# A change to a kernel

A Trainium2 kernel in raw Bass. Each change is traced through the code before it is run; then its result is given, and at the end why.

## The kernel

This version passes the check below. Parts that the changes do not touch are left out, as marked.

~~~python
from contextlib import ExitStack
import concourse.bass as bass
from concourse import mybir
F32 = mybir.dt.float32
BF16 = mybir.dt.bfloat16
I32 = mybir.dt.int32
I16 = mybir.dt.int16
ALU = mybir.AluOpType
ACT = mybir.ActivationFunctionType
AX = mybir.AxisListType
P = 128
N = 6250
D = 256
DC = D // P
HEADS, HD = 8, 32
E = 206250
NB = 50
FULL = N // P
TAIL = N - FULL * P
ET = -(-E // P)
ETAIL = E - (ET - 1) * P
CH = 16
CI = 104
NI = CH * CI
# ... lines 25 to 37 stand in the diff
        self.keep = ExitStack()
        self.taken = []
    def sem(self, name):
        self.taken.append(self.nc.alloc_semaphore(name=name))
        return self.taken[-1]
# ... lines 43 to 47 left out
def chained(engine, sem, start=0):
    count = [start]
    def link(instruction):
        count[0] += 1
        instruction.then_inc(sem, 1)
        engine.wait_ge(sem, count[0])
    return link
# ... lines 55 to 69 left out
def layernorm_stats(nc, st, name, x, stats, mean, rstd, tmp, inner=None):
    inner_done = st.sem(f"{name}_inner_done")
    stat_done = st.sem(f"{name}_stat_done")
    chain = st.sem(f"{name}_chain")
# ... lines 74 to 102 left out
        def _(act):
            act.wait_ge(var_ready, 1)
            nc.scalar.activation(tmp[:], rstd[:], ACT.Sqrt).then_inc(root_ready, 1)
def load_x(nc, st, name, x_dram, x):
    zeroed = st.sem(f"{name}_zeroed")
    loaded = st.sem(f"{name}_loaded")
    with nc.Block() as block:
        @block.vector
        def _(dve):
            nc.vector.memset(x[:, FULL:NB, :], 0.0).then_inc(zeroed, 1)
        @block.sync
        def _(sp):
            sp.dma_start(x[:, 0:FULL, :], x_dram[0:FULL * P, :].rearrange("(b p) d -> p b d", p=P)).then_inc(loaded, 16)
            sp.wait_ge(zeroed, 1)
            sp.dma_start(x[0:TAIL, FULL, :], x_dram[FULL * P:N, :]).then_inc(loaded, 16)
            sp.wait_ge(loaded, 32)
def project_qkv(nc, st, x, mean, rstd, ident, ones, weights, biases, q_all, kv_dram):
    with ExitStack() as ctx:
# ... lines 121 to 125 left out
        pt = ctx.enter_context(nc.psum_tensor("qkv_pt", [P, 2, 512], F32))
        pq = ctx.enter_context(nc.psum_tensor("qkv_pq", [P, 2, 512], F32))
# ... lines 128 to 135 left out
        stored = [st.sem(f"qkv_stored{k}") for k in range(2)]
        with nc.Block() as block:
# ... lines 138 to 185 left out
            def _(act):
                with act.Fori(0, NB // 2) as h:
                    b = h * 2
                    for k in range(2):
                        act.wait_ge(xt_psum, b + k + 1)
                        act.wait_ge(products, b)
                        nc.scalar.copy(xt[:, k, :], pt[:, k, 0:D]).then_inc(xt_ready, 1)
# ... lines 193 to 211 stand in the diff
        behind = sb("behind", [P, NB])
        many = sb("many", [P, FULL + 1])
# ... lines 214 to 220 left out
        table = sb("table", [P, IG, FULL + 1])
        got_row = sb("got_row", [P, IG, P], I32)
        got_col = sb("got_col", [P, IG, P], I32)
        rowf = sb("rowf", [P, IG, P])
        key = sb("key", [P, IG, P], I16)
# ... lines 226 to 234 stand in the diff
        counts_done = st.sem("it_counts_done")
        summed = st.sem("it_summed")
# ... lines 237 to 241 left out
        stored = st.sem("it_stored")
        NBLK = FULL + 1
# ... lines 244 to 269 stand in the diff
                        nc.gpsimd.indirect_dma_start(got[:, g, :], None, scratch[name],
                                                     bass.IndirectOffsetOnAxis(ap=tile_int[:, g:g + 1], axis=0)).then_inc(gathered, 16)
# ... lines 272 to 278 stand in the diff
                        pe.wait_ge(turned_out, n - 1)
                    of = rowf if n % 2 == 0 else colf
                    nc.tensor.transpose(turned[:, n % 2, 0:P], of[:, n // 2, :], ident[:]).then_inc(turned_ready, 1)
            @block.vector
# ... lines 283 to 295 stand in the diff
                link(nc.vector.tensor_scalar(behind[:], total[:, 0:NB], float(P - 1), None, ALU.add))
# ... lines 297 to 308 left out
                wide = [P, IG, NBLK]
# ... lines 310 to 330 left out
                for n in range(2 * IG):
# ... lines 332 to 343 stand in the diff
        kg = sb("kg", [P, RING, QUAD, D])
        index = sb("index", [P, RING, QUAD], I32)
# ... lines 346 to 351 stand in the diff
        index_ready = st.sem("sc_index_ready")
        hot_ready = st.sem("sc_hot_ready")
        hot_turned = st.sem("sc_hot_turned")
        hot_t_ready = st.sem("sc_hot_t_ready")
# ... lines 356 to 361 stand in the diff
            def _(pool):
                nc.gpsimd.memset(col[:, NI:NI + QUAD], 0).then_inc(index_ready, 1)
                nc.gpsimd.tensor_copy(index[:, 0, :], col[:, 0:QUAD]).then_inc(index_ready, 1)
                with pool.Fori(0, QUADS // RING) as s:
                    for u in range(RING):
# ... lines 367 to 369 left out
                        nc.gpsimd.tensor_copy(index[:, (u + 1) % RING, :],
                                              col[:, bass.ds((q + 1) * QUAD, QUAD)]).then_inc(index_ready, 1)
# ... lines 372 to 376 left out
            def _(pe):
                def turn(u):
# ... lines 379 to 384 stand in the diff
                    for u in range(2):
                        q = s * 2 + u
                        blk = load_blocks(nc, item_block, q, mybir.EngineType.PE)
                        pe.wait_ge(hot_t_ready, q + 1)
                        for half in range(2):
                            pe.wait_ge(product_ready, q * 2 + half + 1)
# ... lines 391 to 394 left out
                            last.then_inc(q_expanded, 1)
# ... lines 396 to 401 stand in the diff
                    nc.scalar.copy(hot_t[:, u, :, :].rearrange("p j n -> p (j n)"), pt[:, u, 0:QUAD * P]).then_inc(hot_t_ready, 1)
# ... lines 403 to 411 left out
            def _(dve):
                def one_hots(q, u):
                    for j in range(QUAD):
                        last = nc.vector.tensor_scalar(hot[:, u, j, :], iota_free[:], rel[:, bass.ds(q * QUAD + j, 1)], None, ALU.is_equal)
# ... lines 416 to 427 stand in the diff
                            for j in (2 * half, 2 * half + 1):
                                dve.wait_ge(gathered[v * QUAD + j], s * 16 + 16)
                            dve.wait_ge(reduced, q * 2 + half + 1)
                            nc.vector.tensor_tensor(product[:, pair, :].rearrange("p j d -> p (j d)"),
                                                    kg[:, v, pair, :].rearrange("p j d -> p (j d)"),
                                                    pq[:, u, half, :], ALU.mult).then_inc(product_ready, 1)
                            dve.wait_ge(product_ready, q * 2 + half + 5)
                            nc.vector.tensor_reduce(
# ... lines 436 to 441 stand in the diff
    keys_flat = keys.rearrange("i e -> (i e)")
    GROUPS = CI // QUAD
    with ExitStack() as ctx:
        def sb(name, shape, dt=F32):
            return ctx.enter_context(nc.sbuf_tensor(f"sm_{name}", shape, dt))
# ... lines 447 to 459 left out
        turned = ctx.enter_context(nc.psum_tensor("sm_turned", [P, 2, 512], F32))
# ... lines 461 to 464 left out
        chain = st.sem("sm_chain")
# ... lines 466 to 559 left out
def aggregate(nc, st, probs, v_dram, rel, col, item_block, iota_free, acc):
    with ExitStack() as ctx:
        def sb(name, shape, dt=F32):
            return ctx.enter_context(nc.sbuf_tensor(f"ag_{name}", shape, dt))
# ... lines 564 to 566 left out
        weighted = sb("weighted", [P, 2, QUAD, AW])
        sums = ctx.enter_context(nc.psum_tensor("ag_sums", [P, 2, QUAD, 512], F32))
# ... lines 569 to 572 left out
        weighted_ready = st.sem("ag_weighted_ready")
        summed = st.sem("ag_summed")
        added = st.sem("ag_added")
        QUADS = NI // QUAD
        with nc.Block() as block:
# ... lines 578 to 593 left out
            def _(act):
                with act.Fori(0, QUADS // 2) as s:
                    for u in range(2):
                        q = s * 2 + u
                        act.wait_ge(added, q * 4)
                        nc.scalar.copy(weighted[:, u, :, D:D + HEADS], probs[:, bass.ds(q * QUAD, QUAD), :]).then_inc(p_ready, 1)
# ... lines 600 to 613 left out
            def _(dve):
                def weigh(q, v, s):
# ... lines 616 to 619 left out
                    for half in range(2):
                        pair = slice(2 * half, 2 * half + 2)
                        for j in (2 * half, 2 * half + 1):
                            dve.wait_ge(gathered[v * QUAD + j], s * 16 + 16)
                        nc.vector.tensor_tensor(
# ... lines 625 to 627 left out
                            ALU.mult).then_inc(weighted_ready, 1)
                def add(q, v):
                    u = v % 2
                    blk = load_blocks(nc, item_block, q, mybir.EngineType.DVE)
                    for j in range(QUAD):
                        dve.wait_ge(summed, q * 2 + j // 2 + 1)
                        dve.wait_ge(added, q * 4 + j + 4)
# ... lines 635 to 641 stand in the diff
                        q = s * RING + v
# ... lines 643 to 649 left out
def attention_output(nc, st, acc, x, wo, bo, ident, ones):
    with ExitStack() as ctx:
# ... lines 652 to 654 left out
        rows = ctx.enter_context(nc.sbuf_tensor("ao_rows", [P, 2, D], F32))
        turned = ctx.enter_context(nc.sbuf_tensor("ao_turned", [P, 2, D], F32))
        pt = ctx.enter_context(nc.psum_tensor("ao_pt", [P, 2, 512], F32))
        po = ctx.enter_context(nc.psum_tensor("ao_po", [P, 2, 512], F32))
        w_loaded = st.sem("ao_w_loaded")
        chain = st.sem("ao_chain")
# ... lines 661 to 667 left out
            def _(sp):
                sp.dma_start(w[:], wo.rearrange("(c p) n -> p c n", p=P)).then_inc(w_loaded, 16)
                sp.dma_start(bias[:], bo.rearrange("(a n) -> a n", a=1)).then_inc(w_loaded, 16)
# ... lines 671 to 689 left out
            def _(act):
                with act.Fori(0, NB // 2) as h:
                    b = h * 2
                    for k in range(2):
                        act.wait_ge(po_ready, b)
                        act.wait_ge(pt_ready, b + k + 1)
                        nc.scalar.copy(turned[:, k, :], pt[:, k, 0:D]).then_inc(turned_ready, 1)
# ... lines 697 to 713 left out
def turn(nc, st, name, x, affine, xt, ident, scale=None, shift=None):
    with ExitStack() as ctx:
        rows = ctx.enter_context(nc.sbuf_tensor(f"{name}_rows", [P, 2, D], F32))
        pt = ctx.enter_context(nc.psum_tensor(f"{name}_pt", [P, 2, 512], F32))
# ... lines 718 to 767 left out
        def sb(name, shape, dt=F32):
            return ctx.enter_context(nc.sbuf_tensor(f"ro_{name}", shape, dt))
# ... lines 770 to 777 left out
        pt = ctx.enter_context(nc.psum_tensor("ro_pt", [P, 2, 512], F32))
        loaded = st.sem("ro_loaded")
        product = st.sem("ro_product")
# ... lines 781 to 783 left out
        chain = st.sem("ro_chain")
# ... lines 785 to 789 left out
            def _(sp):
                sp.dma_start(w[:], wr.rearrange("(c p) e -> p c e", p=P)).then_inc(loaded, 16)
                sp.dma_start(bias[:], br.rearrange("(e a) -> e a", a=1)).then_inc(loaded, 16)
# ... lines 793 to 856 left out
        def sb(what, shape, dt=F32):
            return ctx.enter_context(nc.sbuf_tensor(f"{name}_{what}", shape, dt))
# ... lines 859 to 861 left out
        both = sb("both", [P, NB, EX])
# ... lines 863 to 865 left out
        count = sb("count", [P, EX])
# ... lines 867 to 872 left out
        table = sb("table", [1, listed, EX])
# ... lines 874 to 876 left out
        chain = st.sem(f"{name}_chain")
        masks_ready = st.sem(f"{name}_masks_ready")
        summed = st.sem(f"{name}_summed")
        with nc.Block() as block:
            @block.gpsimd
            def _(pool):
                nc.gpsimd.iota(node[:], pattern=[[P, NB]], base=0, channel_multiplier=1,
                               allow_small_or_imprecise_dtypes=True).then_inc(made, 1)
                nc.gpsimd.iota(tile_no[:], pattern=[[1, listed]], base=0, channel_multiplier=0,
                               allow_small_or_imprecise_dtypes=True).then_inc(made, 1)
            @block.tensor
            def _(pe):
                pe.wait_ge(masks_ready, 1)
                flat = both[:].rearrange("p b e -> p (b e)")
                nc.tensor.matmul(ps[:, 0, 0:NB * EX], ones[:], flat, start=True, stop=True)
                nc.tensor.matmul(ps[:, 1, 0:NB * EX], before[:], flat, start=True, stop=True).then_inc(summed, 1)
# ... lines 893 to 937 left out
        zero = ctx.enter_context(nc.sbuf_tensor(f"{name}_zero", [P, D], F32))
        made = st.sem(f"{name}_made")
        stored = st.sem(f"{name}_stored")
        with nc.Block() as block:
            @block.vector
            def _(dve):
                nc.vector.memset(zero[:], 0.0).then_inc(made, 1)
            @block.sync
            def _(sp):
                sp.wait_ge(made, 1)
                sp.dma_start(rows_dram.rearrange("(t p) d -> p t d", p=P),
                             zero[:].unsqueeze(1).to_broadcast([P, blocks, D])).then_inc(stored, 16)
                sp.wait_ge(stored, 16)
def scatter_rows(nc, st, name, x, affine, scatter, rows_dram):
    picks = len(scatter)
    steps = len(affine)
    RS = 7
    assert NX % RS == 0
    with ExitStack() as ctx:
        rows = ctx.enter_context(nc.sbuf_tensor(f"{name}_rows", [P, RS, D], F32))
# ... lines 958 to 1009 left out
def gather_rows(nc, st, name, y_dram, gather, shares, x):
    picks = len(gather)
    RD = 6
# ... lines 1013 to 1015 left out
        rows = ctx.enter_context(nc.sbuf_tensor(f"{name}_rows", [P, RD, picks, D], F32))
# ... lines 1017 to 1069 left out
def mixture_tiles(nc, st, rows_dram, y_dram, expert_of, w1, b1, w2, b2, gamma, beta, ident):
    H = w1.shape[2]
    HC = H // P
    with ExitStack() as ctx:
        def sb(name, shape, dt=F32):
            return ctx.enter_context(nc.sbuf_tensor(f"mx_{name}", shape, dt))
# ... lines 1076 to 1079 left out
        rows = sb("rows", [P, 4, D])
        xt = sb("xt", [P, 2, D])
        raw = sb("raw", [P, 2, H])
# ... lines 1083 to 1087 left out
        pt = ctx.enter_context(nc.psum_tensor("mx_pt", [P, 2, 512], F32))
        py = ctx.enter_context(nc.psum_tensor("mx_py", [P, 2, 512], F32))
        loaded = st.sem("mx_loaded")
# ... lines 1091 to 1257 left out
def load_experts(nc, expert_of, tile, engine, many=1):
    _, values = nc.values_load_multi_w_load_instructions(
        expert_of[0:1, bass.ds(tile, many)], engines=[engine], min_val=0, max_val=EX - 1,
        skip_runtime_bounds_check_because="slots caps the experts' numbers at EX - 1")
    return values
def gate_and_values(nc, st, xt, w1, b1, w2, b2, gcn_w, h_dram, ident, gate, h):
    R = w1.shape[1]
    assert R == P
    with ExitStack() as ctx:
        def sb(name, shape, dt=F32):
            return ctx.enter_context(nc.sbuf_tensor(f"ga_{name}", shape, dt))
        w1_sb, w2_sb, gw = sb("w1", [P, DC, R]), sb("w2", [R, D]), sb("gw", [P, DC])
        b1_sb, b2_sb = sb("b1", [P, 1]), sb("b2", [P, DC])
        total = sb("total", [P, DC])
# ... lines 1272 to 1277 left out
        loaded = st.sem("ga_loaded")
        product = st.sem("ga_product")
# ... lines 1280 to 1282 left out
        chain = st.sem("ga_chain")
# ... lines 1284 to 1346 left out
def graph_values(nc, st, h, degree, dis, g, g_dram, ident):
    with ExitStack() as ctx:
        g_rows = ctx.enter_context(nc.sbuf_tensor("gv_rows", [NB, P], F32))
        root = ctx.enter_context(nc.sbuf_tensor("gv_root", [P, NB], F32))
        pt = ctx.enter_context(nc.psum_tensor("gv_pt", [P, 512], F32))
        chain = st.sem("gv_chain")
# ... lines 1353 to 1355 left out
        turned = st.sem("gv_turned")
        rows_ready = st.sem("gv_rows_ready")
        stored = st.sem("gv_stored")
        with nc.Block() as block:
# ... lines 1360 to 1369 left out
            def _(act):
                act.wait_ge(more, 1)
                nc.scalar.activation(root[:], dis[:], ACT.Sqrt).then_inc(rooted, 1)
            @block.tensor
            def _(pe):
                pe.wait_ge(g_ready, 1)
                nc.tensor.transpose(pt[0:NB, 0:P], g[:], ident[:]).then_inc(turned, 1)
            @block.sync
            def _(sp):
                sp.wait_ge(rows_ready, 1)
                sp.dma_start(g_dram.rearrange("(b n) a -> b (n a)", b=NB), g_rows[:]).then_inc(stored, 16)
                sp.wait_ge(stored, 16)
# ... lines 1382 to 1452 stand in the diff
        chain = st.sem(f"{name}_chain")
        with nc.Block() as block:
            @block.vector
            def _(dve):
                link = chained(dve, chain)
                link(nc.vector.tensor_copy(whole[:], col[:, 0:NI]))
                link(nc.vector.tensor_scalar(high[:], col[:, 0:NI], 7, None, ALU.arith_shift_right))
# ... lines 1460 to 1465 stand in the diff
            return ctx.enter_context(nc.sbuf_tensor(f"gu_{name}", shape, dt))
# ... lines 1467 to 1469 left out
        rows = sb("rows", [P, 2, D])
        factor = sb("factor", [P, 2, D])
        loaded = st.sem("gu_loaded")
        chain = st.sem("gu_chain")
# ... lines 1474 to 1479 left out
            def _(sp):
                sp.dma_start(bias[:], gcn_b.rearrange("(a n) -> a n", a=1).to_broadcast([P, 1])).then_inc(loaded, 16)
# ... lines 1482 to 1511 left out
        def sb(name, shape, dt=F32):
            return ctx.enter_context(nc.sbuf_tensor(f"r1_{name}", shape, dt))
# ... lines 1514 to 1521 left out
        loaded = st.sem("r1_loaded")
# ... lines 1523 to 1527 left out
        chain = st.sem("r1_chain")
# ... lines 1529 to 1533 left out
            def _(sp):
                sp.dma_start(wg_sb[:], wg.rearrange("(c p) e -> p c e", p=P)).then_inc(loaded, 16)
                sp.dma_start(bg_sb[:], bg.rearrange("(a e) -> a e", a=1)).then_inc(loaded, 16)
# ... lines 1537 to 1600 left out
        def sb(name, shape, dt=F32):
            return ctx.enter_context(nc.sbuf_tensor(f"rt_{name}", shape, dt))
        wd_sb = sb("wd", [P, EX, HC, D])
        bd_sb = sb("bd", [P, EX, D])
        rows = sb("rows", [P, 2, 2, D])
# ... lines 1606 to 1610 left out
        py = ctx.enter_context(nc.psum_tensor("rt_py", [P, 2, 2, 512], F32))
        loaded = st.sem("rt_loaded")
        came = [st.sem(f"rt_came{u}") for u in range(2)]
        turned = st.sem("rt_turned")
# ... lines 1615 to 1686 left out
            def _(act):
                act.sem_inc(h_ready, 2)
                with act.Fori(0, STEPS) as s:
                    for hc in range(HC):
                        act.wait_ge(h_used, s * HC + hc + 1)
                        act.wait_ge(h_product, s * HC + hc + 1)
                        nc.scalar.activation(hidden[:, hc, :], ph[:, hc % 2, 0:2 * P], ACT.Gelu, bias=b1_sb[:, hc:hc + 1]).then_inc(h_ready, 1)
# ... lines 1694 to 1725 left out
        def _(sp):
            for to, of in pairs:
                sp.dma_start(to, of).then_inc(moved, 16)
            sp.wait_ge(moved, 16 * len(pairs))
def load_columns(nc, st, name, pairs):
    moved = st.sem(f"{name}_moved")
    with nc.Block() as block:
        @block.sync
        def _(sp):
            for to, of in pairs:
                sp.dma_start(to, of.rearrange("(c p) -> p c", p=P), allow_slow_non_contiguous=True).then_inc(moved, 16)
            sp.wait_ge(moved, 16 * len(pairs))
def build(nc, a, out):
    st = Stage(nc)
    keep = st.keep
# ... lines 1741 to 1747 stand in the diff
    h_dram, g_dram = dram("h_values", (NB * P, 1)), dram("g_values", (NB * P, 1))
    def sb(ctx, name, shape, dt=F32):
        return ctx.enter_context(nc.sbuf_tensor(name, shape, dt))
    ident, before = sb(keep, "ident", [P, P]), sb(keep, "before", [P, P])
    iota_free, iota_part = sb(keep, "iota_free", [P, P]), sb(keep, "iota_part", [P, 1])
    ones, order = sb(keep, "ones", [P, P]), sb(keep, "order", [P, EX])
# ... lines 1754 to 1756 left out
    degree = sb(keep, "degree", [P, NB])
    constants(nc, st, ident, before, iota_free, iota_part, ones, order)
# ... lines 1759 to 1765 stand in the diff
        with ExitStack() as queries:
            q_all = sb(queries, "q_all", [P, NB, D])
            with ExitStack() as nodes:
                x = sb(nodes, "x_first", [P, NB, D])
                load_x(nc, st, "x_first", a["x"], x)
# ... lines 1771 to 1785 stand in the diff
        x_dram = dram("x_between", (P, NB, D))
        move(nc, st, "x_out", [(x_dram, x[:])])
    st.hand_back()
    with ExitStack() as ctx:
# ... lines 1790 to 1815 left out
        with ExitStack() as gnn:
            gate = sb(gnn, "gate", [P, D])
            h, dis, g = sb(gnn, "h", [P, NB]), sb(gnn, "dis", [P, NB]), sb(gnn, "g", [P, NB])
            sums = sb(gnn, "neighbour_sums", [P, NB])
# ... lines 1820 to 1824 left out
                                a["L1_gnn_gcn_w"], h_dram, ident, gate, h)
# ... lines 1826 to 1839 stand in the diff
            hidden_channels = a["L1_ffn_W1"].shape[1]
            rows_dram, y_dram = dram("routed_rows", ((T2 + 1) * P, D)), dram("routed_y", (T2 * P, D))
# ... lines 1842 to 1876 left out
~~~

## The check

Each version is built for the chip and then run in the instruction-level simulator with its race detector on. The run must end, and the outputs must be finite and agree with the reference within bounds. A version can fail by a data race, a semaphore race, a deadlock, NaN or inf, wrong values, a read of memory that it has not written, or a refusal by the build. The simulator fills memory that was never written with NaN and refuses most reads of bytes that still belong to an earlier tile.

## Change 1, to the kernel above

~~~diff
--- before.py
+++ after.py
@@ -25,13 +25,18 @@
 IG = NI // P
 assert NI >= ET + FULL + 1
 PAD_ROW = 8192
+RP = 125
+SL = 2048
+KEY_EXPONENT = 0x30000000
+assert P * SL >= ET * P
 BIG = 1.0e38
 CL = CI * P
 EPS = 1e-5
 EX = 8
 QUAD = 4
+GROUP = 16
 RING = 4
-AW = D + HEADS + 1
+AW = D + HEADS
 class Stage:
     def __init__(self, nc):
         self.nc = nc
@@ -193,19 +198,124 @@
                     for k in range(2):
                         act.wait_ge(products, b + k + 1)
                         nc.scalar.activation(q_all[:, bass.ds(b + k, 1), :].rearrange("p a d -> p (a d)"), pq[:, k, 0:D], ACT.Copy, scale=float(HD) ** -0.5).then_inc(q_out, 1)
-def item_tables(nc, st, row_in, col_in, scratch, ident, ones, rel, col):
-    RP = 125
+def sort_edges(nc, st, src, dst, scratch, rowf, ident, iota_part):
     RE = E // RP
-    assert RP * RE == E
+    assert RP * RE == E and N <= 1 << 13
+    CHUNKS = SL // P
+    with ExitStack() as ctx:
+        def sb(name, shape, dt=F32):
+            return ctx.enter_context(nc.sbuf_tensor(f"so_{name}", shape, dt))
+        raw = [sb("raw_src", [P, SL], I32), sb("raw_dst", [P, SL], I32)]
+        keys = [sb("keys0", [P, SL]), sb("keys1", [P, SL])]
+        part_int = sb("part_int", [P, 1], I32)
+        bits = sb("bits", [P, 8], I32)
+        sign = sb("sign", [P, 8])
+        change = sb("change", [P, 8])
+        turned = ctx.enter_context(nc.psum_tensor("so_turned", [P, SL], F32))
+        padded = st.sem("so_padded")
+        loaded = st.sem("so_loaded")
+        chain = st.sem("so_chain")
+        exchanged = st.sem("so_exchanged")
+        to_turn = st.sem("so_to_turn")
+        half_turned = st.sem("so_half_turned")
+        half_out = st.sem("so_half_out")
+        decoded = st.sem("so_decoded")
+        stored = st.sem("so_stored")
+        MERGES = 7
+        buffers = []
+        with nc.Block() as block:
+            @block.sync
+            def _(sp):
+                sp.wait_ge(padded, 2)
+                sp.dma_start(raw[0][0:RP, 0:RE], src.rearrange("(p e) -> p e", p=RP)).then_inc(loaded, 16)
+                sp.dma_start(raw[1][0:RP, 0:RE], dst.rearrange("(p e) -> p e", p=RP)).then_inc(loaded, 16)
+                sp.wait_ge(decoded, 1)
+                for of, name in zip(raw, ("rows", "cols")):
+                    sp.dma_start(scratch[name].rearrange("t e -> (t e)").rearrange("(p f) -> p f", p=P), of[:]).then_inc(stored, 16)
+                sp.wait_ge(stored, 32)
+            @block.vector
+            def _(dve):
+                link = chained(dve, chain)
+                nc.vector.memset(raw[0][:], PAD_ROW - 1).then_inc(padded, 1)
+                nc.vector.memset(raw[1][:], 0).then_inc(padded, 1)
+                link(nc.vector.tensor_copy(part_int[:], iota_part[:]))
+                link(nc.vector.memset(bits[:], 0))
+                for n in range(MERGES):
+                    link(nc.vector.tensor_scalar(bits[:, n:n + 1], part_int[:], n, 1, ALU.arith_shift_right, ALU.bitwise_and))
+                link(nc.vector.tensor_copy(sign[:], bits[:]))
+                link(nc.vector.tensor_scalar(sign[:], sign[:], -2.0, 1.0, ALU.mult, ALU.add))
+                link(nc.vector.tensor_tensor(change[:, 1:8], sign[:, 1:8], sign[:, 0:7], ALU.mult))
+                dve.wait_ge(loaded, 32)
+                link(nc.vector.tensor_scalar(raw[0][:], raw[0][:], 13, KEY_EXPONENT, ALU.logical_shift_left, ALU.bitwise_or))
+                link(nc.vector.tensor_tensor(raw[0][:], raw[0][:], raw[1][:], ALU.bitwise_or))
+                link(nc.vector.tensor_scalar(keys[0][:], raw[0][:].bitcast(F32), sign[:, 0:1], None, ALU.mult))
+                state = {"at": 0, "done": 0, "turns": 0}
+                def exchange(half, mirrored=False):
+                    if state["done"]:
+                        dve.wait_ge(exchanged, state["done"])
+                    of, to = (k[:].rearrange("p (n two h) -> p n two h", two=2, h=half)
+                              for k in (keys[state["at"]], keys[1 - state["at"]]))
+                    high = slice(None, None, -1) if mirrored else slice(None)
+                    pair = of[:, :, 0, :], of[:, :, 1, high]
+                    nc.vector.tensor_tensor(to[:, :, 0, :], *pair, ALU.min).then_inc(exchanged, 1)
+                    nc.vector.tensor_tensor(to[:, :, 1, high], *pair, ALU.max).then_inc(exchanged, 1)
+                    state["done"] += 2
+                    state["at"] = 1 - state["at"]
+                def turn_keys():
+                    dve.sem_inc(to_turn, 1)
+                    state["turns"] += 1
+                    dve.wait_ge(half_turned, 2 * state["turns"] - 1)
+                    to = keys[1 - state["at"]]
+                    nc.vector.tensor_copy(to[:, 0:SL // 2], turned[:, 0:SL // 2]).then_inc(half_out, 1)
+                    dve.wait_ge(half_out, 2 * state["turns"])
+                    buffers.append(state["at"])
+                    state["at"] = 1 - state["at"]
+                half = 1
+                while half < SL:
+                    exchange(half, mirrored=True)
+                    finer = half // 2
+                    while finer:
+                        exchange(finer)
+                        finer //= 2
+                    half *= 2
+                for n in range(1, MERGES + 1):
+                    dve.wait_ge(exchanged, state["done"])
+                    link(nc.vector.tensor_scalar(keys[1 - state["at"]][:], keys[state["at"]][:], change[:, n:n + 1], None, ALU.mult))
+                    state["at"] = 1 - state["at"]
+                    turn_keys()
+                    for m in range(n - 1, -1, -1):
+                        exchange(1 << m)
+                    dve.wait_ge(exchanged, state["done"])
+                    turn_keys()
+                    half = SL // 2
+                    while half:
+                        exchange(half)
+                        half //= 2
+                dve.wait_ge(exchanged, state["done"])
+                final = keys[state["at"]][:].bitcast(I32)
+                link(nc.vector.tensor_scalar(raw[0][:], final, 13, (1 << 13) - 1, ALU.arith_shift_right, ALU.bitwise_and))
+                link(nc.vector.tensor_copy(rowf[:], raw[0][:]))
+                nc.vector.tensor_scalar(raw[1][:], final, (1 << 13) - 1, None, ALU.bitwise_and).then_inc(decoded, 1)
+            @block.tensor
+            def _(pe):
+                for n, at in enumerate(buffers):
+                    pe.wait_ge(to_turn, n + 1)
+                    for c in range(CHUNKS):
+                        last = nc.tensor.transpose(turned[:, c * P:(c + 1) * P], keys[at][:, c * P:(c + 1) * P], ident[:])
+                        if c % (CHUNKS // 2) == CHUNKS // 2 - 1:
+                            last.then_inc(half_turned, 1)
+            @block.scalar
+            def _(act):
+                for n, at in enumerate(buffers):
+                    act.wait_ge(half_turned, 2 * n + 2)
+                    nc.scalar.copy(keys[1 - at][:, SL // 2:SL], turned[:, SL // 2:SL]).then_inc(half_out, 1)
+def item_tables(nc, st, rows, scratch, ident, ones, rel, col):
     with ExitStack() as ctx:
         def sb(name, shape, dt=F32):
             return ctx.enter_context(nc.sbuf_tensor(f"it_{name}", shape, dt))
-        raw = sb("raw", [RP, RE], I32)
-        rows = sb("rows", [RP, RE])
-        below = sb("below", [RP, RE])
+        below = sb("below", [P, 2, SL])
         bound = sb("bound", [P, NB])
         count = sb("count", [P, NB])
-        padding = sb("padding", [1, 2 * P], I32)
         ptr = sb("ptr", [P, NB], I32)
         up = sb("up", [P, NB], I32)
         first = sb("first", [P, NB])
@@ -226,9 +336,6 @@
         colf = sb("colf", [P, IG, P])
         total = ctx.enter_context(nc.psum_tensor("it_total", [P, 512], F32))
         turned = ctx.enter_context(nc.psum_tensor("it_turned", [P, 2, 512], F32))
-        loaded = st.sem("it_loaded")
-        pad_made = st.sem("it_pad_made")
-        padded = st.sem("it_padded")
         made = st.sem("it_made")
         counted = st.sem("it_counted")
         chain = st.sem("it_chain")
@@ -244,26 +351,16 @@
         with nc.Block() as block:
             @block.sync
             def _(sp):
-                sp.dma_start(raw[:], row_in.rearrange("(p e) -> p e", p=RP)).then_inc(loaded, 16)
-                for n, (src, dst) in enumerate(((row_in, scratch["rows"]), (col_in, scratch["cols"]))):
-                    flat = dst.rearrange("t e -> (t e)")
-                    sp.dma_start(flat[0:E].rearrange("(a e) -> a e", a=50), src.rearrange("(a e) -> a e", a=50)).then_inc(padded, 16)
-                    if n == 0:
-                        sp.wait_ge(pad_made, 2)
-                    sp.dma_start(dst[ET - 1:ET, ETAIL:P], padding[0:1, n * P + ETAIL:(n + 1) * P]).then_inc(padded, 16)
                 sp.wait_ge(tables_ready, 1)
                 sp.dma_start(scratch["item_block"].rearrange("(g p) -> p g", p=P), block_int[:], allow_slow_non_contiguous=True).then_inc(stored, 16)
                 sp.dma_start(scratch["keys"].rearrange("(g p) e -> p g e", p=P), key[:]).then_inc(stored, 16)
                 sp.wait_ge(stored, 32)
             @block.gpsimd
             def _(pool):
-                nc.gpsimd.memset(padding[0:1, 0:P], PAD_ROW - 1).then_inc(pad_made, 1)
-                nc.gpsimd.memset(padding[0:1, P:2 * P], 0).then_inc(pad_made, 1)
                 nc.gpsimd.iota(bound[:], pattern=[[P, NB]], base=0, channel_multiplier=0,
                                allow_small_or_imprecise_dtypes=True).then_inc(made, 1)
                 nc.gpsimd.iota(item[:], pattern=[[P, IG]], base=0, channel_multiplier=1,
                                allow_small_or_imprecise_dtypes=True).then_inc(made, 1)
-                pool.wait_ge(padded, 64)
                 pool.wait_ge(tiles_ready, 1)
                 for g in range(IG):
                     for got, name in ((got_row, "rows"), (got_col, "cols")):
@@ -272,7 +369,7 @@
             @block.tensor
             def _(pe):
                 pe.wait_ge(counts_done, 1)
-                nc.tensor.matmul(total[:, 0:NB], ones[0:RP, :], count[0:RP, :], start=True, stop=True).then_inc(summed, 1)
+                nc.tensor.matmul(total[:, 0:NB], ones[:], count[:], start=True, stop=True).then_inc(summed, 1)
                 pe.wait_ge(tables_ready, 1)
                 for n in range(2 * IG):
                     if n >= 2:
@@ -283,13 +380,16 @@
             def _(dve):
                 link = chained(dve, chain)
                 dve.wait_ge(made, 2)
-                dve.wait_ge(loaded, 16)
-                link(nc.vector.tensor_copy(rows[:], raw[:]))
-                with dve.Fori(0, NB) as b:
-                    nc.vector.tensor_scalar(below[:], rows[:], bound[0:RP, bass.ds(b, 1)], None, ALU.is_lt).then_inc(counted, 1)
-                    dve.wait_ge(counted, 2 * b + 1)
-                    nc.vector.tensor_reduce(count[0:RP, bass.ds(b, 1)], below[:], AX.X, ALU.add).then_inc(counted, 1)
-                    dve.wait_ge(counted, 2 * b + 2)
+                for k in range(2):
+                    nc.vector.tensor_scalar(below[:, k, :], rows[:], bound[:, k:k + 1], None, ALU.is_lt,
+                                            ALU.add, accum_out=count[:, k:k + 1]).then_inc(counted, 1)
+                with dve.Fori(1, NB // 2) as h:
+                    for k in range(2):
+                        b = h * 2 + k
+                        dve.wait_ge(counted, b - 1)
+                        nc.vector.tensor_scalar(below[:, k, :], rows[:], bound[:, bass.ds(b, 1)], None, ALU.is_lt,
+                                                ALU.add, accum_out=count[:, bass.ds(b, 1)]).then_inc(counted, 1)
+                dve.wait_ge(counted, NB)
                 nc.vector.memset(many[:], 0.0).then_inc(counts_done, 1)
                 dve.wait_ge(summed, 1)
                 link(nc.vector.tensor_copy(ptr[:], total[:, 0:NB]))
@@ -332,12 +432,12 @@
                     dve.wait_ge(turned_ready, n + 1)
                     to = rel if n % 2 == 0 else col
                     nc.vector.tensor_copy(to[:, (n // 2) * P:(n // 2 + 1) * P], turned[:, n % 2, 0:P]).then_inc(turned_out, 1)
-def load_blocks(nc, item_block, q, engine):
+def load_blocks(nc, item_block, q, engine, many=QUAD):
     _, values = nc.values_load_multi_w_load_instructions(
-        item_block[0:1, bass.ds(q * QUAD, QUAD)], engines=[engine], min_val=0, max_val=NB - 1,
+        item_block[0:1, bass.ds(q * many, many)], engines=[engine], min_val=0, max_val=NB - 1,
         skip_runtime_bounds_check_because="item_tables counts at most FULL + 1 block ends before an item")
     return values
-def edge_scores(nc, st, q_all, k_dram, rel, col, item_block, iota_free, ident, scores):
+def edge_scores(nc, st, q_all, k_dram, rel, col, col_lo, col_hi, item_block, iota_free, ident, scores, degree):
     with ExitStack() as ctx:
         def sb(name, shape, dt=F32):
             return ctx.enter_context(nc.sbuf_tensor(f"sc_{name}", shape, dt))
@@ -346,6 +446,11 @@
         hot = sb("hot", [P, 2, QUAD, P])
         hot_t = sb("hot_t", [P, 2, QUAD, P])
         product = sb("product", [P, QUAD, D])
+        low = sb("low", [P, 2, QUAD, P], BF16)
+        high = sb("high", [P, 2, QUAD, NB], BF16)
+        zero = sb("zero", [P, P], BF16)
+        degree_rows = sb("degree_rows", [NB, P])
+        table = ctx.enter_context(nc.psum_tensor("sc_table", [P, 512], F32))
         pt = ctx.enter_context(nc.psum_tensor("sc_pt", [P, 2, 512], F32))
         pq = ctx.enter_context(nc.psum_tensor("sc_pq", [P, 2, 2, 512], F32))
         gathered = [st.sem(f"sc_gathered{k}") for k in range(RING * QUAD)]
@@ -356,6 +461,10 @@
         q_expanded = st.sem("sc_q_expanded")
         product_ready = st.sem("sc_product_ready")
         reduced = st.sem("sc_reduced")
+        zeroed = st.sem("sc_zeroed")
+        column_hot = st.sem("sc_column_hot")
+        column_counted = st.sem("sc_column_counted")
+        degree_out = st.sem("sc_degree_out")
         QUADS = NI // QUAD
         with nc.Block() as block:
             @block.gpsimd
@@ -379,6 +488,9 @@
                     for j in range(QUAD):
                         last = nc.tensor.transpose(pt[:, u, j * P:(j + 1) * P], hot[:, u, j, :], ident[:])
                     last.then_inc(hot_turned, 1)
+                pe.sem_inc(column_counted, 2)
+                pe.wait_ge(zeroed, 1)
+                nc.tensor.matmul(table[0:NB, 0:P], zero[:, 0:NB], zero[:], start=True, stop=False)
                 pe.wait_ge(hot_ready, 1)
                 turn(0)
                 with pe.Fori(0, QUADS // 2) as s:
@@ -396,6 +508,13 @@
                             if half == 0:
                                 pe.wait_ge(hot_ready, q + 2)
                                 turn(1 - u)
+                        pe.wait_ge(column_hot, q * 2 + 2)
+                        for j in range(QUAD):
+                            last = nc.tensor.matmul(table[0:NB, 0:P], high[:, u, j, :], low[:, u, j, :], start=False, stop=False)
+                        last.then_inc(column_counted, 1)
+                nc.tensor.matmul(table[0:NB, 0:P], zero[:, 0:NB], zero[:], start=False, stop=True).then_inc(column_counted, 1)
+                pe.wait_ge(degree_out, 1)
+                nc.tensor.transpose(pt[:, 0, 0:NB], degree_rows[:], ident[0:NB, 0:NB]).then_inc(column_counted, 1)
             @block.scalar
             def _(act):
                 def copy_turned(u):
@@ -416,12 +535,19 @@
                     last.then_inc(hot_ready, 1)
                 nc.vector.memset(rel[:, NI:NI + QUAD], float(P)).then_inc(product_ready, 4)
                 nc.vector.memset(product[:], 0.0).then_inc(reduced, 2)
+                nc.vector.memset(zero[:], 0.0).then_inc(zeroed, 1)
                 one_hots(0, 0)
                 with dve.Fori(0, QUADS // RING) as s:
                     for v in range(RING):
                         q, u = s * RING + v, v % 2
                         dve.wait_ge(hot_turned, q)
                         one_hots(q + 1, 1 - u)
+                        at = bass.ds(q * QUAD, QUAD)
+                        dve.wait_ge(column_counted, q + 1)
+                        for to, of in ((high, col_hi), (low, col_lo)):
+                            shape = [P, QUAD, to.shape[3]]
+                            nc.vector.tensor_tensor(to[:, u, :, :], iota_free[:, 0:shape[2]].unsqueeze(1).to_broadcast(shape),
+                                                    of[:, at].unsqueeze(2).to_broadcast(shape), ALU.is_equal).then_inc(column_hot, 1)
                         for half in range(2):
                             pair = slice(2 * half, 2 * half + 2)
                             dve.wait_ge(q_expanded, q * 2 + half + 1)
@@ -436,6 +562,10 @@
                                 scores[:, bass.ds(q * QUAD + 2 * half, 2), :].rearrange("p j h -> p (j h)"),
                                 product[:, pair, :].rearrange("p j (h d) -> p (j h) d", h=HEADS),
                                 AX.X, ALU.add).then_inc(reduced, 1)
+                dve.wait_ge(column_counted, QUADS + 3)
+                nc.vector.tensor_copy(degree_rows[:], table[0:NB, 0:P]).then_inc(degree_out, 1)
+                dve.wait_ge(column_counted, QUADS + 4)
+                nc.vector.tensor_copy(degree[:], pt[:, 0, 0:NB]).then_inc(degree_out, 1)
 def softmax_over_rows(nc, st, scores, keys, bounce, ident):
     view = scores[:].rearrange("p (c g) h -> p g c h", c=CH)
     largest = scores[:].rearrange("p i h -> p (i h)")
@@ -635,7 +765,7 @@
                         to = acc[:, bass.ds(blk[j], 1), :].rearrange("p a d -> p (a d)")
                         nc.vector.tensor_tensor(to, to, sums[:, u, j, 0:AW], ALU.add).then_inc(added, 1)
                 nc.vector.memset(acc[:], 0.0).then_inc(added, 4)
-                nc.vector.memset(weighted[:, :, :, AW - 1], 1.0).then_inc(weighted_ready, 4)
+                dve.sem_inc(weighted_ready, 4)
                 weigh(0, 0, 0)
                 with dve.Fori(0, QUADS // RING - 1) as s:
                     for v in range(RING):
@@ -1382,71 +1512,80 @@
 def value_of_rows(nc, st, g_dram, rel, item_block, iota_free, weight):
     with ExitStack() as ctx:
         spread = ctx.enter_context(nc.sbuf_tensor("vr_spread", [P, NB * P], F32))
-        product = ctx.enter_context(nc.sbuf_tensor("vr_product", [P, 2 * QUAD, P], F32))
+        product = ctx.enter_context(nc.sbuf_tensor("vr_product", [P, GROUP, P], F32))
         loaded = st.sem("vr_loaded")
         done = st.sem("vr_done")
-        QUADS = NI // QUAD
         with nc.Block() as block:
             @block.sync
             def _(sp):
                 sp.dma_start(spread[:], g_dram.rearrange("n a -> (n a)").unsqueeze(0).to_broadcast([P, NB * P])).then_inc(loaded, 16)
             @block.vector
             def _(dve):
-                nc.vector.memset(product[:], 0.0).then_inc(done, 2 * QUAD)
+                nc.vector.memset(product[:], 0.0).then_inc(done, GROUP)
                 dve.wait_ge(loaded, 16)
-                with dve.Fori(0, QUADS // 2) as s:
-                    for u in range(2):
-                        q = s * 2 + u
-                        blk = load_blocks(nc, item_block, q, mybir.EngineType.DVE)
-                        dve.wait_ge(done, q * QUAD + QUAD)
-                        for j in range(QUAD):
-                            nc.vector.scalar_tensor_tensor(
-                                out=product[:, u * QUAD + j, :], in0=iota_free[:], scalar=rel[:, bass.ds(q * QUAD + j, 1)],
-                                in1=spread[:, bass.ds(blk[j] * P, P)], op0=ALU.is_equal, op1=ALU.mult,
-                                accum_out=weight[:, bass.ds(q * QUAD + j, 1)]).then_inc(done, 1)
-                dve.wait_ge(done, NI + 2 * QUAD)
-def scatter_to_columns(nc, st, name, weight, col_lo, col_hi, iota_free, sums):
+                with dve.Fori(0, NI // GROUP) as s:
+                    blk = load_blocks(nc, item_block, s, mybir.EngineType.DVE, many=GROUP)
+                    for j in range(GROUP):
+                        i = s * GROUP + j
+                        if j % (GROUP // 2) == 0:
+                            dve.wait_ge(done, i + GROUP // 2)
+                        nc.vector.scalar_tensor_tensor(
+                            out=product[:, j, :], in0=iota_free[:], scalar=rel[:, bass.ds(i, 1)],
+                            in1=spread[:, bass.ds(blk[j] * P, P)], op0=ALU.is_equal, op1=ALU.mult,
+                            accum_out=weight[:, bass.ds(i, 1)]).then_inc(done, 1)
+                dve.wait_ge(done, NI + GROUP)
+def scatter_to_columns(nc, st, name, weight, col_lo, col_hi, iota_free, ident, sums):
     with ExitStack() as ctx:
         def sb(what, shape, dt=F32):
             return ctx.enter_context(nc.sbuf_tensor(f"{name}_{what}", shape, dt))
-        low = sb("low", [P, 2, QUAD, P])
-        high = sb("high", [P, 2, QUAD, NB])
+        low = sb("low", [P, 2, GROUP, P])
+        high = sb("high", [P, 2, GROUP, NB])
         zero = sb("zero", [P, P])
+        rows = sb("rows", [NB, P])
         table = ctx.enter_context(nc.psum_tensor(f"{name}_table", [P, 512], F32))
+        turned = ctx.enter_context(nc.psum_tensor(f"{name}_turned", [P, 512], F32))
         zeroed = st.sem(f"{name}_zeroed")
+        chosen = st.sem(f"{name}_chosen")
         ready = st.sem(f"{name}_ready")
         used = st.sem(f"{name}_used")
         out = st.sem(f"{name}_out")
-        QUADS = NI // QUAD
+        GROUPS = NI // GROUP
         with nc.Block() as block:
             @block.tensor
             def _(pe):
                 pe.sem_inc(used, 2)
                 pe.wait_ge(zeroed, 1)
-                nc.tensor.matmul(table[:, 0:NB], zero[:], zero[:, 0:NB], start=True, stop=False)
-                with pe.Fori(0, QUADS // 2) as s:
+                nc.tensor.matmul(table[0:NB, 0:P], zero[:, 0:NB], zero[:], start=True, stop=False)
+                with pe.Fori(0, GROUPS // 2) as s:
                     for u in range(2):
-                        pe.wait_ge(ready, s * 2 + u + 1)
-                        for j in range(QUAD):
-                            last = nc.tensor.matmul(table[:, 0:NB], low[:, u, j, :], high[:, u, j, :], start=False, stop=False)
+                        pe.wait_ge(ready, s * 4 + 2 * u + 2)
+                        for j in range(GROUP):
+                            last = nc.tensor.matmul(table[0:NB, 0:P], high[:, u, j, :], low[:, u, j, :], start=False, stop=False)
                         last.then_inc(used, 1)
-                nc.tensor.matmul(table[:, 0:NB], zero[:], zero[:, 0:NB], start=False, stop=True).then_inc(used, 1)
+                nc.tensor.matmul(table[0:NB, 0:P], zero[:, 0:NB], zero[:], start=False, stop=True).then_inc(used, 1)
+                pe.wait_ge(out, 1)
+                nc.tensor.transpose(turned[:, 0:NB], rows[:], ident[0:NB, 0:NB]).then_inc(used, 1)
             @block.vector
             def _(dve):
                 nc.vector.memset(zero[:], 0.0).then_inc(zeroed, 1)
-                with dve.Fori(0, QUADS // 2) as s:
+                with dve.Fori(0, GROUPS // 2) as s:
                     for u in range(2):
                         q = s * 2 + u
+                        at = bass.ds(q * GROUP, GROUP)
+                        wide, narrow = [P, GROUP, P], [P, GROUP, NB]
                         dve.wait_ge(used, q + 1)
-                        for j in range(QUAD):
-                            at = bass.ds(q * QUAD + j, 1)
-                            nc.vector.tensor_scalar(low[:, u, j, :], iota_free[:], col_lo[:, at], None, ALU.is_equal)
-                            last = nc.vector.tensor_scalar(high[:, u, j, :], iota_free[:, 0:NB], col_hi[:, at], weight[:, at],
-                                                           ALU.is_equal, ALU.mult)
-                        last.then_inc(ready, 1)
-                dve.wait_ge(used, QUADS + 3)
-                nc.vector.tensor_copy(sums[:], table[:, 0:NB]).then_inc(out, 1)
-def split_columns(nc, st, name, col, col_lo, col_hi):
+                        nc.vector.tensor_tensor(high[:, u, :, :], iota_free[:, 0:NB].unsqueeze(1).to_broadcast(narrow),
+                                                col_hi[:, at].unsqueeze(2).to_broadcast(narrow), ALU.is_equal).then_inc(chosen, 1)
+                        nc.vector.tensor_tensor(low[:, u, :, :], iota_free[:].unsqueeze(1).to_broadcast(wide),
+                                                col_lo[:, at].unsqueeze(2).to_broadcast(wide), ALU.is_equal).then_inc(ready, 1)
+                        dve.wait_ge(chosen, q + 1)
+                        nc.vector.tensor_tensor(high[:, u, :, :], high[:, u, :, :],
+                                                weight[:, at].unsqueeze(2).to_broadcast(narrow), ALU.mult).then_inc(ready, 1)
+                dve.wait_ge(used, GROUPS + 3)
+                nc.vector.tensor_copy(rows[:], table[0:NB, 0:P]).then_inc(out, 1)
+                dve.wait_ge(used, GROUPS + 4)
+                nc.vector.tensor_copy(sums[:], turned[:, 0:NB]).then_inc(out, 1)
+def split_columns(nc, st, name, rel, col, col_lo, col_hi):
     with ExitStack() as ctx:
         whole = ctx.enter_context(nc.sbuf_tensor(f"{name}_whole", [P, NI], F32))
         high = ctx.enter_context(nc.sbuf_tensor(f"{name}_high", [P, NI], I32))
@@ -1460,6 +1599,10 @@
                 link(nc.vector.tensor_copy(col_hi[:], high[:]))
                 link(nc.vector.scalar_tensor_tensor(out=col_lo[:], in0=col_hi[:], scalar=-float(P), in1=whole[:],
                                                     op0=ALU.mult, op1=ALU.add))
+                link(nc.vector.tensor_scalar(whole[:], rel[:, 0:NI], 0.0, float(P), ALU.is_lt, ALU.mult))
+                link(nc.vector.tensor_tensor(col_hi[:], col_hi[:], whole[:], ALU.add))
+                link(nc.vector.tensor_scalar(whole[:], rel[:, 0:NI], float(P), float(P), ALU.is_ge, ALU.mult))
+                link(nc.vector.tensor_tensor(col_hi[:], col_hi[:], whole[:], ALU.add))
 def gated_update(nc, st, x, mean, rstd, dis, g, sums, gcn_b, gate):
     with ExitStack() as ctx:
         def sb(name, shape, dt=F32):
@@ -1741,7 +1884,7 @@
     def dram(name, shape, dt=F32):
         return nc.dram_tensor(name, shape, dt, kind="Internal").ap()
     k_dram, v_dram = dram("k_table", (NB * P, D)), dram("v_table", (NB * P, D))
-    scratch = {"rows": dram("edge_rows", (ET, P), I32), "cols": dram("edge_cols", (ET, P), I32),
+    scratch = {"rows": dram("edge_rows", (SL, P), I32), "cols": dram("edge_cols", (SL, P), I32),
                "item_block": dram("item_block", (NI,), I32), "keys": dram("item_keys", (NI, P), I16)}
     rel_dram, col_dram = dram("item_rel", (P, NI)), dram("item_col", (P, NI), I32)
     bounce = [dram(f"bounce{n}", (P, 1)) for n in range(2)]
@@ -1759,7 +1902,10 @@
     with ExitStack() as ctx:
         rel, col = sb(ctx, "rel", [P, NI + QUAD]), sb(ctx, "col", [P, NI + QUAD], I32)
         item_block = sb(ctx, "item_block_sb", [1, NI], I32)
-        item_tables(nc, st, a["dst"], a["src"], scratch, ident, ones, rel, col)
+        with ExitStack() as edges:
+            rows = sb(edges, "sorted_rows", [P, SL])
+            sort_edges(nc, st, a["src"], a["dst"], scratch, rows, ident, iota_part)
+            item_tables(nc, st, rows, scratch, ident, ones, rel, col)
         move(nc, st, "items", [(item_block[:], scratch["item_block"].rearrange("(a i) -> a i", a=1)),
                                (rel_dram, rel[:, 0:NI]), (col_dram, col[:, 0:NI])])
         scores = sb(ctx, "scores", [P, NI, HEADS])
@@ -1771,15 +1917,12 @@
                 layernorm_stats(nc, st, "ln_attention", x, stats, mean, rstd, tmp)
                 project_qkv(nc, st, x, mean, rstd, ident, ones, [a[f"L0_gnn_W{n}"] for n in "qkv"],
                             [a[f"L0_gnn_b{n}"] for n in "qkv"], q_all, (k_dram, v_dram))
-            edge_scores(nc, st, q_all, k_dram, rel, col, item_block, iota_free, ident, scores)
+            col_lo, col_hi = sb(queries, "col_lo", [P, NI]), sb(queries, "col_hi", [P, NI])
+            split_columns(nc, st, "split", rel, col, col_lo, col_hi)
+            edge_scores(nc, st, q_all, k_dram, rel, col, col_lo, col_hi, item_block, iota_free, ident, scores, degree)
         softmax_over_rows(nc, st, scores, scratch["keys"], bounce, ident)
         acc = sb(ctx, "acc", [P, NB, AW])
         aggregate(nc, st, scores, v_dram, rel, col, item_block, iota_free, acc)
-        copied = st.sem("degree_copied")
-        with nc.Block() as block:
-            @block.vector
-            def _(dve):
-                nc.vector.tensor_copy(degree[:], acc[:, :, AW - 1]).then_inc(copied, 1)
         x = sb(ctx, "x_second", [P, NB, D])
         load_x(nc, st, "x_second", a["x"], x)
         attention_output(nc, st, acc, x, a["L0_gnn_Wo"], a["L0_gnn_bo"], ident, ones)
@@ -1826,14 +1969,14 @@
             graph_values(nc, st, h, degree, dis, g, g_dram, ident)
             with ExitStack() as edges:
                 rel, col = sb(edges, "rel_again", [P, NI]), sb(edges, "col_again", [P, NI], I32)
-                col_lo, col_hi = sb(edges, "col_lo", [P, NI]), sb(edges, "col_hi", [P, NI])
+                col_lo, col_hi = sb(edges, "col_lo_again", [P, NI]), sb(edges, "col_hi_again", [P, NI])
                 weight = sb(edges, "weight", [P, NI])
                 item_block = sb(edges, "item_block_again", [1, NI], I32)
                 move(nc, st, "items_again", [(item_block[:], scratch["item_block"].rearrange("(a i) -> a i", a=1)),
                                              (rel[:], rel_dram), (col[:], col_dram)])
-                split_columns(nc, st, "split", col, col_lo, col_hi)
+                split_columns(nc, st, "split_again", rel, col, col_lo, col_hi)
                 value_of_rows(nc, st, g_dram, rel, item_block, iota_free, weight)
-                scatter_to_columns(nc, st, "neighbours", weight, col_lo, col_hi, iota_free, sums)
+                scatter_to_columns(nc, st, "neighbours", weight, col_lo, col_hi, iota_free, ident, sums)
             gated_update(nc, st, x, mean, rstd, dis, g, sums, a["L1_gnn_gcn_b"], gate)
         st.hand_back()
         with ExitStack() as ffn:
~~~

### Trace

1. The hunks, in order:
- Constants `RP`, `SL=2048`, `KEY_EXPONENT`, `GROUP=16`; `AW` becomes 264.
- New `sort_edges`: `raw`, `keys`, PSUM `so_turned`, nine semaphores.
- `item_tables`: takes `rows`, drops its loads and padding, counts through `accum_out`, matmul over 128 partitions.
- `load_blocks` takes `many`.
- `edge_scores`: `low`, `high`, `zero`, `degree_rows`, PSUM `sc_table`, four semaphores, one more transpose into `pt[:, 0, 0:NB]`.
- `aggregate`: the memset of the last column becomes `sem_inc`.
- `value_of_rows`, `scatter_to_columns`: groups of 16, table turned round.
- `split_columns` takes `rel`.
- `build`: `scratch` of `(SL, P)`, new calls, `degree` no longer copied from `acc`.

2. Sort data. RE = 206250/125 = 1650, which is below 2048. `padded` 2 precedes the loads and DVE waits `loaded` 32, so its reads of memset partitions 125 to 127 are ordered. Key = 0x30000000 | row<<13 | col; the largest is 0x33FFE000, a normal positive float. The decode `>>13 & 8191` gives the row, since 0x30000000>>13 = 0x18000 has its low 13 bits clear. `sign[:,7]` comes from a zero bit, so the last direction is ascending and all signs end at +1.

3. Sort network. Mirrored halves run 1 to 1024 with finer steps, sorting each row. Merge n turns chunks of 128, exchanges at distances 2^(n-1) to 1 over the partition number, turns back, then exchanges 1024 to 1. `exchange` waits `state["done"]` before overwriting the other buffer. The operands are [P, n, h], three dimensions. The sequence closes as a bitonic merge.

4. Sort turning. Are the two halves of PSUM separate? 1024 fp32 are two banks. PE increments `half_turned` at c=7 and c=15. DVE reads banks 0 and 1 after 2t-1, ACT reads banks 2 and 3 after 2t. DVE waits `half_out` 2t before any later `sem_inc(to_turn, 1)`, so the next turn is ordered after both reads. The Trainium skill (the TensorE page) says matmuls complete in program order, so the count at c=7 covers c=0 to 6. `buffers` is filled in the vector body, defined before the tensor and scalar bodies. When bodies execute is not printed; their written order suits it.

5. Call order. Was `item_tables(a["dst"], a["src"])` the same orientation as `sort_edges(a["src"], a["dst"])`? Rows were dst and are now src. `degree` was counted by rows (dst) and is now counted by columns (dst again). The attention and GCN orientations do swap. E = 6250 + 2·100000 fits a graph with both directions and self-loops, where the swap changes nothing, but the inputs are not printed. This stays a residual risk of wrong values.

6. Counting. The first two ops use slots 0 and 1. At b=2 the wait is `counted` 1, so op 0 is done; at b=49 the wait is 48, so op 47 is done. `dve.wait_ge(counted, NB)` precedes `counts_done`. Padding row 8191 is never below 49·128=6272. All 128 partitions and 50 columns of `count` are written before the matmul. Closed, given that `op1=ALU.add` names the accumulation.

7. Duplicates in columns. A tile crossing a block edge appears in two items. `split_columns` adds 128 to `col_hi` where `rel` < 0 or ≥ 128, so `iota_free[:, 0:NB]` never matches and each edge counts once. Each write is linked, including the reuse of `whole`.

8. `edge_scores` column pipeline. `column_counted` starts at 2; DVE waits q+1: 1 at q=0, 3 at q=2, which is PE's group 0. PE waits `column_hot` 2q+2: 2 at q=0, 832 at q=415. DVE makes the hot tiles of q before it waits for `q_expanded` of q, so no cycle forms. With QUADS=416 the ending count is 2+416+1 = 419 = QUADS+3. PSUM: table 1 + pt 2 + pq 4 = 7 banks.

9. `pt` at the end. Who else uses `pt[:, 0]`? `turn(1 - u)` runs in every trip, with no guard for the last. At q=415, u=1, PE runs `turn(0)` and writes `pt[:, 0, 0:512]` as turn number 417. ACT's `copy_turned(0)` reads `pt[:, 0, 0:QUAD * P]` and increments `hot_t_ready`. The ACT loop around it is left out; the pipeline, one copy per turn, implies copy number 417 for this turn.

10. Does anything order copy 417 before the new transpose? PE's waits on ACT are `pe.wait_ge(hot_t_ready, q + 1)`, at most 416 at q=415, placed before turn 417. That covers copies 1 to 416, including the last one of `pt[:, 1]`. After it PE waits `product_ready` 831 and 832, `hot_ready` 417, `column_hot` 832, then `degree_out` 1. All of these are DVE increments.

11. Could DVE carry the order from ACT? Its last waits are `hot_turned` 415, `column_counted` 416, `q_expanded` up to 832, `gathered`, `reduced`, `product_ready`, then `column_counted` 419. None is raised by copy 417. The expansions of q=415 read `hot_t[:, 1]`, made by copy 416. So `nc.tensor.transpose(pt[:, 0, 0:NB], degree_rows[:], ...)` writes columns 0 to 49 of bank `pt[0]` with nothing ordering it after ACT's read. It is the same bank and the same partitions. The old kernel had no write of `pt` after the last turn, so the unawaited copy was harmless there. The Trainium skill (the PSUM page) asks for a semaphore guard by bank and quadrant between two such engines. DVE's `tensor_copy(degree[:], pt[:, 0, 0:NB])` has the same gap against ACT.

12. `aggregate`. `weighted` with AW=264 is filled by `weigh` and ACT. The removed memset owned only column 264, which no longer exists; its four counts come from `sem_inc`. Closed.

13. `value_of_rows`. At j=0 the wait is i+8, with 16 seeded: ops up to i-9 are done, which covers slots 0 to 7. At j=8 it covers slots 8 to 15. The final wait is NI+16. Closed.

14. `scatter_to_columns`. `used` 2 + 104 + 1 = 107 = GROUPS+3. PE waits 2q+2. The in-place multiply waits `chosen` q+1. Here the turned output has its own bank `{name}_turned`, unlike step 9. Closed.

15. Weighing. Sorting, counting and the layer-1 changes hold as printed. The orientation swap rests on a symmetric graph and the `accum_out` form on the builder. The earliest specific fault is the reuse of `pt[:, 0]` by the degree transpose, unordered with ACT's last copy. On a normal schedule that copy has long finished, so values would survive, but a detector that looks for ordering should report it. The forecast is a data race on PSUM, with some doubt because the ACT loop lines are not printed.

Verdict before the run: it fails with a data race (chance of passing: 36 in 100).

### Result

The version failed with a data race.

~~~text
PsumBankConflict: PSUM bank conflict (core 0): PE WRITE(sc_pt) and the earlier Activation READ(sc_pt) both use PSUM bank 1, partitions 0-31, and nothing orders them: the earlier instruction is Activation instruction #532 and engine PE is only synchronized with Activation instructions through #531.
Prior Instruction I-1929 : ACT TensorCopy wait:S[sc_hot_turned]>=R[Activation_tmp_1926] out=[dt.float32@sc_hot_t_set:[[1024, 128], [1, 512]]] in=[dt.float32@sc_pt_set:[[1024, 128], [1, 512]]]  update:S[sc_hot_t_ready]++1
Current Instruction I-1902 :  PE Matmult wait:S[sc_degree_out]>=1 out=[dt.float32@sc_pt_set:[[1024, 128], [1, 50]]] in=[dt.float32@ident_set:[[128, 50], [1, 50]], dt.float32@sc_degree_rows_set:[[128, 50], [1, 128]]] start_tensor_calc=True stop_tensor_calc=True is_transpose=True tile_size=(64, 128) tile_position=(0, 0)  update:S[sc_column_counted]++1
~~~

## Trying a fix

Steps 9 to 11 found it. Activation #532 is copy 417, reading `sc_pt`; PE's synchronization through #531 matches its last `hot_t_ready` wait, 416. The degree transpose waits only `sc_degree_out`. PE needs `hot_t_ready` at `QUADS + 1`; DVE's later read inherits that order.

~~~diff
--- before.py
+++ after.py
@@ -514,4 +514,5 @@
                         last.then_inc(column_counted, 1)
                 nc.tensor.matmul(table[0:NB, 0:P], zero[:, 0:NB], zero[:], start=False, stop=True).then_inc(column_counted, 1)
+                pe.wait_ge(hot_t_ready, QUADS + 1)
                 pe.wait_ge(degree_out, 1)
                 nc.tensor.transpose(pt[:, 0, 0:NB], degree_rows[:], ident[0:NB, 0:NB]).then_inc(column_counted, 1)
~~~

The new wait takes in Activation #532 before PE rewrites `pt[:, 0]`. The count is 417: one turn before the loop and 416 in it, one `hot_t_ready` each. The message shows that the last copy does run, and it waits on a turn already issued, so a deadlock is unlikely. What remains is a fault that the race hid: wrong values if the swapped edge orientation matters, or a slip in left-out later lines. Chance of passing: 82 in 100.

The patched version passed the check.

The run confirms that the added wait closes the reported gap and that neither a deadlock nor wrong values follow; the patched version was not run on a chip. It cures the fault with an order that was missing: all of the change stays, and only overlap of the degree transpose with ACT's last copy is given up. The tie of copy 417 to the ACT loop rests partly on left-out lines.

## Why change 1 failed

The deciding rule, from the Trainium skill's PSUM page, is that two engines on one bank and quadrant need an order, reads included; the check applies it here. Before the change nothing in `edge_scores` wrote `pt` after the last `turn(1 - u)`, so PE needed no wait on the surplus copy. On a chip a real overlap raises `PSUM_COLLISION`. The intervening DVE work probably lets that copy finish first. Its data are never used, but an overlap would still end the run with status 1004.

The trace in hindsight. The forecast was right, and steps 9 to 11 decided it. Step 9 rested on the omitted ACT loop; the message settles that its last copy exists and is unawaited. Step 5's doubt about the src/dst swap and step 6's doubt about `accum_out` are settled for this check by the patched version, which keeps both. Step 4 left the order in which the block bodies run to the builder; the pass shows that it suits `buffers`. The second gap in step 11, DVE's copy out of `pt`, closes with the same wait, because DVE waits for the transpose that follows it.

To carry over. When a one-off use of a PSUM tile is added after a pipelined loop that runs one stage ahead, count the surplus last producer and consumer and check that some wait covers that final consumer before another engine reads or writes that bank and quadrant again.
